# A change to a kernel

A Trainium2 kernel in Tile. Each change is traced through the code before it is run; then its result is given, and at the end why.

## The inputs

From the reference program:

~~~python
kernel_name = 'mk_gnn_preln_d1_gnn_r8_e6f850'
def setup_inputs(seed: int=0):
    np.random.seed(seed)
    _w = jnp.asarray
    def _rec_inputs():
        import jax
        import jax.numpy as jnp
        _gk = jax.random.key(seed)
        x = -0.000202 + 1 * jax.random.normal(jax.random.fold_in(_gk, 1), (12500, 128), jnp.float32)
        _s = jax.random.randint(jax.random.fold_in(_gk, 2), (200000,), 0, 12500, jnp.int32)
        _d = jax.random.randint(jax.random.fold_in(_gk, 3), (200000,), 0, 12500, jnp.int32)
        _loop = jnp.arange(12500, dtype=jnp.int32)
        src = jnp.concatenate([_s, _d, _loop])
        dst = jnp.concatenate([_d, _s, _loop])
        _o = jnp.argsort(dst, stable=True)
        src = src[_o]
        dst = dst[_o]
        edge_attr_20 = -8.62073e-06 + 0.999901 * jax.random.normal(jax.random.fold_in(_gk, 12), (412500, 20), jnp.float32)
        edge_weight = jax.random.uniform(jax.random.fold_in(_gk, 13), (412500,), jnp.float32, 0.0, 0.999999)
        return (x, src, dst, edge_attr_20, edge_weight)
    x, src, dst, edge_attr_20, edge_weight = _rec_inputs()
    def _L0_gnn_setup():
        import jax, jax.numpy as jnp
        import numpy as np
        N_ATOMS = 6250
        N_EDGES = 200000
        N_ATOM_BASIS = 128
        N_RBF = 20
        N_FILTERS = 128
        LOG2 = 0.6931471805599453
        def ssp(x):
            return jax.nn.softplus(x) - LOG2
        key = jax.random.key(seed)
        ks = jax.random.split(key, 16)
        x = jax.random.normal(ks[0], (N_ATOMS, N_ATOM_BASIS), dtype=jnp.float32)
        f_ij = jax.random.normal(ks[1], (N_EDGES, N_RBF), dtype=jnp.float32)
        rcut_ij = jax.random.uniform(ks[2], (N_EDGES,), dtype=jnp.float32)
        idx_i = jnp.sort(jax.random.randint(ks[3], (N_EDGES,), 0, N_ATOMS))
        idx_j = jax.random.randint(ks[4], (N_EDGES,), 0, N_ATOMS)
        s = lambda fi: 1.0 / np.sqrt(fi)
        W_in2f = jax.random.normal(ks[5], (N_ATOM_BASIS, N_FILTERS), dtype=jnp.float32) * s(N_ATOM_BASIS)
        W_f1 = jax.random.normal(ks[6], (N_RBF, N_FILTERS), dtype=jnp.float32) * s(N_RBF)
        b_f1 = jnp.zeros((N_FILTERS,), dtype=jnp.float32)
        W_f2 = jax.random.normal(ks[7], (N_FILTERS, N_FILTERS), dtype=jnp.float32) * s(N_FILTERS)
        b_f2 = jnp.zeros((N_FILTERS,), dtype=jnp.float32)
        W_o1 = jax.random.normal(ks[8], (N_FILTERS, N_ATOM_BASIS), dtype=jnp.float32) * s(N_FILTERS)
        b_o1 = jnp.zeros((N_ATOM_BASIS,), dtype=jnp.float32)
        W_o2 = jax.random.normal(ks[9], (N_ATOM_BASIS, N_ATOM_BASIS), dtype=jnp.float32) * s(N_ATOM_BASIS)
        b_o2 = jnp.zeros((N_ATOM_BASIS,), dtype=jnp.float32)
        return {'x': x, 'f_ij': f_ij, 'rcut_ij': rcut_ij, 'idx_i': idx_i, 'idx_j': idx_j, 'W_in2f': W_in2f, 'W_f1': W_f1, 'b_f1': b_f1, 'W_f2': W_f2, 'b_f2': b_f2, 'W_o1': W_o1, 'b_o1': b_o1, 'W_o2': W_o2, 'b_o2': b_o2}
    _L0_gnn_all = _L0_gnn_setup()
    _L0_gnn_in = {k: v for k, v in _L0_gnn_all.items() if k in ('W_in2f', 'W_f1', 'b_f1', 'W_f2', 'b_f2', 'W_o1', 'b_o1', 'W_o2', 'b_o2')}
    del _L0_gnn_all
    return {'x': x, 'src': src, 'dst': dst, 'edge_attr_20': edge_attr_20, 'edge_weight': edge_weight, 'L0_gnn_W_in2f': _L0_gnn_in['W_in2f'], 'L0_gnn_W_f1': _L0_gnn_in['W_f1'], 'L0_gnn_b_f1': _L0_gnn_in['b_f1'], 'L0_gnn_W_f2': _L0_gnn_in['W_f2'], 'L0_gnn_b_f2': _L0_gnn_in['b_f2'], 'L0_gnn_W_o1': _L0_gnn_in['W_o1'], 'L0_gnn_b_o1': _L0_gnn_in['b_o1'], 'L0_gnn_W_o2': _L0_gnn_in['W_o2'], 'L0_gnn_b_o2': _L0_gnn_in['b_o2']}
~~~

## The kernel

This version passes the check below. Parts that the changes do not touch are left out, as marked.

~~~python
from contextlib import ExitStack
import concourse.bass as bass
import concourse.tile as tile
from concourse import mybir
from concourse.ap import dram_disjoint_views
from concourse.masks import make_identity
from concourse._compat import with_exitstack
F32 = mybir.dt.float32
BF16 = mybir.dt.bfloat16
F16 = mybir.dt.float16
I32 = mybir.dt.int32
AF = mybir.ActivationFunctionType
ALU = mybir.AluOpType
PSUM = bass.MemoryType.PSUM
P = 128
TG = 16
CH = 512
NCHUNK = TG * P // CH
QT = CH // P
SEGS = (64, 56, 32, 24, 14, 12)
RW = P + 1
VIEWS = 16
BG = 8
ZR = 8
ZN = 4
WR = 32
UT = 6
BIG = float(1 << 11)
EPS = 1e-5
FIRST = 64
NEAR = 2 * P
def ceil_div(a, b):
    return -(-a // b)
@with_exitstack
def gnn_kernel(
# ... lines 36 to 52 left out
    out: bass.AP,
    n_edges: int,
):
    nc = tc.nc
    N, D = x.shape
    NG, _, RBF, _ = f_t.shape
    NT = NG * TG
    assert D == P and src_t.shape == (P, NT)
    NTILE = ceil_div(N, P)
    SUMT = ceil_div(N + P, P)
    parts = next(n for n in range(3, SUMT + 1) if SUMT % n == 0)
    const = ctx.enter_context(tc.tile_pool(name="const", bufs=1))
    NBLK = NTILE
    NFLAG = 6 * len(SEGS) + 9
    QB = QT * NBLK
    assert sum(SEGS) == NG
    NCH = ceil_div(n_edges, CH)
    class Segment:
        def __init__(self, k):
            self.g0 = sum(SEGS[:k])
            self.c0 = self.g0 * NCHUNK
            self.c1 = min((self.g0 + SEGS[k]) * NCHUNK, NCH)
            own = [c * CH * N // n_edges for c in (self.c0, self.c1)]
            self.b0 = max(0, own[0] - P // 2) // (P * BG) * BG
            self.b1 = min(NBLK, ceil_div(own[1] + P // 2, P * BG) * BG)
            mean = (SEGS[k] * TG * P - (own[1] - own[0])) / QT * P / N
            self.T = int(ceil_div(2 * (2 * mean + 4 * (2 * mean) ** 0.5), P))
            def low(m):
                return max(0, int(m - 5 * m ** 0.5)) // ZR * ZR
            self.low = low(mean)
            self.low_last = low(mean * (N % P or P) / P)
            self.rows = self.row(NBLK)
            self.table = tc.dram_tile([self.rows, RW], F32, name=f"slots{k}")
            self.views = dram_disjoint_views(self.table[:, :], VIEWS + 1)
            self.clears = []
            self.cleared = self.c0 + (self.c1 - self.c0) // 2 if k == 0 else self.c0
        def tiles(self, b):
            return self.T + (self.b0 <= b < self.b1)
        def row(self, b):
            return (b * self.T + min(max(b - self.b0, 0), self.b1 - self.b0)) * P
    def sbuf(name, shape, dtype=F32):
        return const.tile(shape, dtype, name=name)
    def spread(t, n):
        return t[:, None, :].to_broadcast([t.shape[0], n, P])
    QN = QT * P
    NQ = ceil_div(N, QN)
    NC = NG * NCHUNK
    NPART = ceil_div(NC, P)
    WP = 3 * WR
# ... lines 102 to 112 left out
    win, wf1, wf2, wo1, wo2 = (sbuf(n, [P, P]) for n in ("win", "wf1", "wf2", "wo1", "wo2"))
    bf1, nbf1, bo1 = (sbuf(n, [P, 1]) for n in ("bf1", "nbf1", "bo1"))
    bf2, bo2 = (sbuf(n, [P, P]) for n in ("bf2", "bo2"))
    before = sbuf("before", [P, P])
# ... lines 117 to 119 left out
    flag = sbuf("flag", [1, 1], I32)
    after = sbuf("after", [P, P], F16)
# ... lines 122 to 127 left out
    bad = sbuf("bad", [1, NFLAG])
# ... lines 129 to 133 left out
    segs = [Segment(k) for k in range(len(SEGS))]
    ln = ctx.enter_context(tc.tile_pool(name="ln", bufs=2))
    state = ctx.enter_context(tc.tile_pool(name="state", bufs=1))
    early_room = state.tile([P, NTILE * P], F32, name="early_room", tag="agg")
# ... lines 138 to 144 left out
    def early_row(k):
        return early_room[0:1, rows_at + k * NC:rows_at + (k + 1) * NC]
    first = early_row(0).bitcast(I32)
    base, last_w, strays, kept_in = (early_row(k) for k in range(1, 5))
    def load_x(q):
        n = min(QT, NTILE - q * QT)
        full = min(n, N // P - q * QT)
        xb = ln.tile([P, QT, P], F32, name="xb")
        if full < n:
            nc.vector.memset(xb[:, full:n, :], 0.0)
            nc.sync.dma_start(xb[:N % P, full, :], x[q * QN + full * P:N, :])
        if full:
            nc.sync.dma_start(xb[:, :full, :], x[q * QN:q * QN + full * P, :]
                              .rearrange("(c p) f -> p c f", p=P))
        return xb
    def first_load(i):
        h = heads[i]
        nc.sync.dma_start(first[:, h], dst_c[h, 0:1].rearrange("c o -> o c"))
    def bounds(i):
        h = heads[i]
        c0 = h.start
        while c0 < h.stop:
            t = table_of[c0]
            c1 = next((c for c in range(c0, h.stop) if table_of[c] != t), h.stop)
            nc.gpsimd.memset(base[:, c0:c1], float(tables[t][0]))
            nc.gpsimd.memset(last_w[:, c0:c1], float(tables[t][1] - WR))
            c0 = c1
    def shift(i):
        h = heads[i]
        nc.vector.tensor_sub(strays[:, h], first[:, h], base[:, h])
        nc.vector.tensor_scalar(kept_in[:, h], strays[:, h], 0.0, None, op0=ALU.max)
        nc.vector.tensor_tensor(kept_in[:, h], kept_in[:, h], last_w[:, h], op=ALU.min)
        nc.vector.tensor_copy(shifts[i], kept_in[:, h])
        nc.vector.tensor_tensor(strays[:, h], strays[:, h], kept_in[:, h], op=ALU.not_equal)
        nc.vector.tensor_reduce(bad[:, NFLAG - 1 - i:NFLAG - i], strays[:, h],
                                axis=mybir.AxisListType.X, op=ALU.max)
    def part_load(k):
        c0, n = parts_c[k]
        nc.sync.dma_start(dc[k][:n, :], dst_c[c0:c0 + n, :])
    def relative(k):
        n = parts_c[k][1]
        d0 = ln.tile([P, 1], F32, name="d0")
        nc.vector.tensor_copy(d0[:n, :], dc[k][:n, 0:1])
        nc.vector.tensor_scalar(rel[:n, k, :], dc[k][:n, :], d0[:n, :], None, op0=ALU.subtract)
    def rel_store(k):
        c0, n = parts_c[k]
        nc.sync.dma_start(rel_d[c0:c0 + n, :], rel[:n, k, :])
    def ranges(psum):
        ends = ln.tile([P, 2, NPART], F32, name="ends", bufs=1)
# ... lines 194 to 200 left out
        worst = ln.tile([P, 1], F32, name="worst_rel", bufs=1)
        nc.vector.tensor_reduce(worst, ends, axis=mybir.AxisListType.XY, op=ALU.max)
        nbad = psum.tile([P, QT, P], F32, name="nbad", tag="acc")[:1, 0, :1]
        nc.tensor.matmul(nbad, worst, ones, start=True, stop=True)
# ... lines 205 to 243 left out
        nc.vector.scalar_tensor_tensor(after, ident, BIG, after, op0=ALU.mult, op1=ALU.add)
        nc.vector.tensor_scalar(rest_of, after, -1.0, 1.0, op0=ALU.mult, op1=ALU.add)
    def biases(psum):
        nc.vector.tensor_scalar(nbf1, bf1, -1.0, None, op0=ALU.mult)
        left = ln.tile([1, P], F32, name="bf2_left", bufs=1)
        b12 = psum.tile([P, QT, P], F32, name="b12", tag="acc")[0:1, 0, :]
        nc.tensor.matmul(b12, bf1, wf2, start=True, stop=True)
        nc.vector.tensor_add(left, b12, bf2[0:1, :])
        for k in range(3):
            part = ln.tile([1, P], BF16, name="bf2_part", bufs=3)
            nc.vector.tensor_copy(part, left)
            if k < 2:
                nc.vector.tensor_sub(left, left, part)
            nc.sync.dma_start(bf2_p[k:k + 1, :], part)
    def late_loads():
        nc.sync.dma_start(wo1, w_o1)
        nc.sync.dma_start(wo2, w_o2)
        nc.sync.dma_start(bo1, b_o1[:, None])
        nc.sync.dma_start(bo2, b_o2[None, :].to_broadcast([P, P]))
    early = {}
    def make_h(q, psum):
        n = min(QT, NTILE - q * QT)
        xb = early.pop(q, None)
        if xb is None:
            xb = load_x(q)
            for _ in range(3):
                yield
        st = ln.tile([P, QT, 6], F32, name="st")
        mv = ln.tile([P, QT, 2], F32, name="mv")
# ... lines 273 to 275 left out
        rs = ln.tile([P, QT], F32, name="rs")
        nc.scalar.activation(rs[:, :n], mv[:, :n, 1], AF.Ln, bias=eps)
        nc.scalar.activation(rs[:, :n], rs[:, :n], AF.Exp, scale=-0.5)
        yield
        ve = ln.tile([P, QT], F32, name="ve")
        nc.vector.tensor_scalar(ve[:, :n], mv[:, :n, 1], EPS, -0.5, op0=ALU.add, op1=ALU.mult)
        r2 = ln.tile([P, QT], F32, name="r2")
        nc.vector.tensor_mul(r2[:, :n], rs[:, :n], rs[:, :n])
        nc.vector.tensor_mul(r2[:, :n], r2[:, :n], ve[:, :n])
        nc.vector.scalar_tensor_tensor(rs[:, :n], r2[:, :n], 1.5, rs[:, :n],
                                       op0=ALU.add, op1=ALU.mult)
        for i in range(n):
            nc.vector.tensor_scalar(xb[:, i, :], xb[:, i, :], mv[:, i, 0:1], rs[:, i:i + 1],
                                    op0=ALU.subtract, op1=ALU.mult)
        yield
        xps = psum.tile([P, QT, P], F32, name="xps", tag="acc")
        for i in range(n):
            nc.tensor.transpose(xps[:, i, :], xb[:, i, :], ident)
        xT = ln.tile([P, QT, P], F32, name="xT")
        nc.scalar.activation(xT[:, :n, :], xps[:, :n, :], AF.Relu)
        yield
        hps = psum.tile([P, QT, P], F32, name="hps", tag="acc")
        for i in range(n):
            nc.tensor.matmul(hps[:, i, :], xT[:, i, :], win, start=True, stop=True)
        hb = ln.tile([P, QT, 3, P], BF16, name="hb")
        nc.scalar.activation(hb[:, :n, 0, :], hps[:, :n, :], AF.Copy)
        yield
        left = ln.tile([P, QT, P], F32, name="left")
        nc.vector.tensor_sub(left[:, :n, :], hps[:, :n, :], hb[:, :n, 0, :])
        nc.scalar.activation(hb[:, :n, 1, :], left[:, :n, :], AF.Copy)
        yield
        nc.vector.tensor_sub(hb[:, :n, 2, :], left[:, :n, :], hb[:, :n, 1, :])
        for (b, rows), table in zip(tables, h3_t):
            lo = max(0, b - q * QN) // P
            hi = min(n, (b + rows - q * QN) // P)
            if lo < hi:
                r = q * QN + lo * P - b
                nc.sync.dma_start(
                    table[r:r + (hi - lo) * P, :].rearrange("(c p) f -> p c f", p=P),
                    hb[:, lo:hi, :, :].rearrange("p c k f -> p c (k f)"))
                if b + rows == QN:
                    yield
            if q == NQ - 1:
                for r in range(NTILE * P - b, rows, P):
                    if r >= 0:
                        nc.sync.dma_start(table[r:r + P, :], none)
        nc.sync.dma_start(
            h3[q * QN:q * QN + n * P, :].rearrange("(c p) f -> p c f", p=P),
            hb[:, :n, :, :].rearrange("p c k f -> p c (k f)"))
        yield
    def softplus_parts(a, r, z, bias):
        nc.scalar.activation(a, z, AF.Abs, bias=bias)
        nc.scalar.activation(r, z, AF.Relu, bias=bias)
    def softplus_end(a, r):
        nc.scalar.activation(a, a, AF.Exp, scale=-1.0)
        nc.scalar.activation(a, a, AF.Ln, bias=half, scale=0.5)
        nc.vector.tensor_add(r, r, a)
    def finish(t0, n, sT, edge, quad, psum):
        n0 = t0 * P
        full = min(n, N // P - t0)
        rest = N - n0 - full * P if full < n else 0
        xo = quad.tile([P, QT, P], F32, name="xo")
        pieces = []
        if full:
            pieces.append((P, slice(0, full), slice(n0, n0 + full * P)))
        if rest:
            pieces.append((rest, slice(full, n), slice(n0 + full * P, N)))
        for p, cs, rows in pieces:
            nc.scalar.dma_start(xo[:p, cs, :], x[rows, :].rearrange("(c p) f -> p c f", p=p))
        z = psum.tile([P, 2, CH], F32, name="z_out", tag="z")[:, 0, :n * P]
        nc.tensor.matmul(z, wo1, sT, start=True, stop=True)
        a = edge.tile([P, QT, P], F32, name="a_out")
        r = edge.tile([P, QT, P], F32, name="r_out")
        a_n = a[:, :n, :].rearrange("p c f -> p (c f)")
        r_n = r[:, :n, :].rearrange("p c f -> p (c f)")
        softplus_parts(a_n, r_n, z, bo1)
        softplus_end(a_n, r_n)
        v = psum.tile([P, QT, P], F32, name="v_out", tag="v", bufs=3)
        for i in range(n):
            nc.tensor.matmul(v[:, i, :], r[:, i, :], wo2, start=True, stop=True)
        for p, cs, rows in pieces:
            xi = xo[:p, cs, :]
            nc.vector.tensor_add(xi, xi, spread(bo2[:p, :], xi.shape[1]))
            nc.vector.tensor_add(xi, xi, v[:p, cs, :])
            nc.sync.dma_start(out[rows, :].rearrange("(c p) f -> p c f", p=p), xi)
    def anyway(edge, quad, psum):
        none = edge.tile([P, SUMT // parts * P], F32, name="none", bufs=1)
        nc.vector.memset(none, 0.0)
        rows = sums[:, :].rearrange("(p a c) f -> a p (c f)", p=P, a=parts)
        for a in range(parts):
            nc.sync.dma_start(rows[a], none)
        with tc.For_i(0, NG, 1) as g:
            f = edge.tile([P, CH], F32, name="f")
            for j in range(NCHUNK):
                nc.sync.dma_start(f[32 * j:32 * j + RBF, :],
                                  f_t[bass.ds(g, 1), j].rearrange("b k n -> k (b n)"))
            ends = []
            for name, t in (("src", src_t), ("dst", dst_t)):
                e = edge.tile([P, TG], I32, name=name)
                nc.sync.dma_start(e, t[:, bass.ds(g * TG, TG)])
                ends.append(e)
            rcut = edge.tile([P, TG], F32, name="rcut")
            nc.sync.dma_start(rcut, rcut_t[:, bass.ds(g * TG, TG)])
            src = edge.tile([P, TG], F32, name="src_f")
            nc.vector.tensor_copy(src, ends[0])
            a = edge.tile([P, NCHUNK, CH], F32, name="a")
            r = edge.tile([P, NCHUNK, CH], F32, name="r")
            for c in range(NCHUNK):
                z = psum.tile([P, 2, CH], F32, name="z")[:, 0, :]
                nc.tensor.matmul(z, wf1[32 * c:32 * c + RBF, :], f[32 * c:32 * c + RBF, :],
                                 start=True, stop=True)
                softplus_parts(a[:, c, :], r[:, c, :], z, bf1)
            softplus_end(a, r)
            count = edge.tile([P, TG], F32, name="count")
            other = edge.tile([P, TG], F32, name="other")
            row = edge.tile([P, TG], I32, name="row")
            for t in range(TG):
                c, i = divmod(t, QT)
                nodes = psum.tile([P, P], F32, name="nodes")
                nc.tensor.transpose(nodes, src[:, t:t + 1].to_broadcast([P, P]), ident)
                same = quad.tile([P, P], F32, name="same")
                nc.vector.tensor_scalar(same, nodes, src[:, t:t + 1], rcut[:, t:t + 1],
                                        op0=ALU.is_equal, op1=ALU.mult)
                mark = quad.tile([P, P], F32, name="mark")
# ... lines 400 to 403 left out
                nc.vector.tensor_scalar(other[:, one], src[:, one], -1.0, spare,
                                        op0=ALU.mult, op1=ALU.add)
                nc.vector.scalar_tensor_tensor(other[:, one], count[:, one], 0.0, other[:, one],
                                               op0=ALU.is_gt, op1=ALU.mult)
                nc.vector.tensor_add(row[:, one], other[:, one], src[:, one])
                near = quad.tile([P, 3, P], BF16, name="near")
                nc.gpsimd.indirect_dma_start(
                    out=near.rearrange("p k f -> p (k f)"), out_offset=None, in_=h3[:, :],
                    in_offset=bass.IndirectOffsetOnAxis(ap=ends[1][:, one], axis=0))
                v = psum.tile([P, P], F32, name="v", bufs=3)
                nc.tensor.matmul(v, r[:, c, i * P:(i + 1) * P], wf2, start=True, stop=True)
                hg = quad.tile([P, P], F32, name="hg")
                nc.vector.tensor_add(hg, near[:, 1, :], near[:, 2, :])
                nc.vector.tensor_add(hg, hg, near[:, 0, :])
                m = quad.tile([P, P], F32, name="m")
                nc.vector.tensor_add(m, v, bf2)
                nc.vector.tensor_mul(m, m, hg)
                acc = psum.tile([P, P], F32, name="acc")
                nc.tensor.matmul(acc, same, m, start=True, stop=True)
                o = quad.tile([P, P], F32, name="o")
                nc.scalar.activation(o, acc, AF.Copy)
                nc.gpsimd.indirect_dma_start(
                    out=sums[:, :], out_offset=bass.IndirectOffsetOnAxis(ap=row[:, one], axis=0),
                    in_=o, in_offset=None, compute_op=ALU.add)
        for t0 in range(0, NTILE, QT):
            n = min(QT, NTILE - t0)
            o = quad.tile([P, QT, P], F32, name="s_out")
            nc.sync.dma_start(o[:, :n, :], sums[t0 * P:(t0 + n) * P, :].rearrange("(c p) f -> p c f", p=P))
            tps = psum.tile([P, QT, P], F32, name="t_out", tag="nodes")
            for i in range(n):
                nc.tensor.transpose(tps[:, i, :], o[:, i, :], ident)
            sT = quad.tile([P, QT, P], F32, name="sT")
            nc.scalar.activation(sT[:, :n, :], tps[:, :n, :], AF.Copy)
            finish(t0, n, sT[:, :n, :].rearrange("p c f -> p (c f)"), edge, quad, psum)
    with tc.tile_pool(name="edge", bufs=2) as edge, tc.tile_pool(
        name="quad", bufs=3
    ) as quad, tc.tile_pool(name="psum", bufs=1, space=PSUM) as psum, tc.tile_pool(name="state_ps", bufs=1, space=PSUM) as state_ps:
        NB = 2
        SB = 8
        kept = {}
        free = state_ps.tile([P, CH], F32, name="free")[:, :QB]
        free_v = free.rearrange("p (t b) -> p t b", b=NBLK)
        count_ps = state_ps.tile([P, P], F32, name="count_ps")
        def clear(seg):
            todo = []
            def put(b, e, low):
                half = seg.tiles(b) * P // 2
                v = seg.views[VIEWS][seg.row(b):seg.row(e), :].rearrange(
                    "(r c) f -> r (c f)", c=half)
                for q in range(0, 2 * (e - b), P):
                    n = min(P, 2 * (e - b) - q)
                    for r in range(low, half - low, ZN * ZR):
                        w = min(ZN * ZR, half - low - r)
                        todo.append((
                            v[q:q + n, r * RW:(r + w) * RW].rearrange("r (k f) -> r k f", f=ZR * RW),
                            zero[:n, None, :].to_broadcast([n, w // ZR, ZR * RW])))
            full = (NBLK - 1) // BG * BG
            for b, e in ((0, seg.b0), (seg.b0, min(seg.b1, full)), (seg.b1, full)):
                if b < e:
                    put(b, e, seg.low)
            for b in range(full, NBLK):
                low = seg.low if b < NBLK - 1 else seg.low_last
                half = seg.tiles(b) * P // 2
                n = (half - 2 * low) // ZR
                for r in range(2):
                    r0 = seg.row(b) + r * half + low
                    todo.append((seg.views[VIEWS][r0:r0 + n * ZR, :]
                                 .rearrange("(q c) f -> q (c f)", c=ZR), zero[:n, :]))
            return todo
        class Group:
            def __init__(self, g):
                self.g = g
                self.seg = next(s for s in segs if s.g0 * NCHUNK <= g * NCHUNK < s.c1)
                self.n = min(NCHUNK, NCH - g * NCHUNK)
                if g % NB == 0:
                    f = edge.tile([P, NB, CH], F32, name="f")
                    for j in range(NCHUNK):
                        nc.sync.dma_start(f[32 * j:32 * j + RBF, :, :],
                                          f_t[g:g + NB, j].rearrange("b k n -> k b n"))
                    kept["f"] = f
                self.f = kept["f"][:, g % NB, :]
                i = g - self.seg.g0
                if i % SB == 0:
                    w = min(SB, ceil_div(self.seg.c1, NCHUNK) - g) * TG
                    cols = slice(g * TG, g * TG + w)
                    src_i = edge.tile([P, SB * TG], I32, name="src_i")
                    nc.sync.dma_start(src_i[:, :w], src_t[:, cols])
                    rcut = edge.tile([P, SB * TG], F32, name="rcut")
                    nc.sync.dma_start(rcut[:, :w], rcut_t[:, cols])
                    kept["cols"] = [w, src_i, rcut]
                self.cols = kept["cols"]
                self.at = slice(i % SB * TG, (i % SB + 1) * TG)
                if g == 0:
                    rel_store(0)
                self.rel = edge.tile([WP, NCHUNK, CH], BF16, name="rel", bufs=4)
# ... lines 499 to 503 left out
            def rows(self, c):
                k = self.g * NCHUNK + c
                t = table_of[k]
                i = int(k >= FIRST)
                at = k - heads[i].start
                self.near[c] = edge.tile([WP, P], BF16, name="near", bufs=8)
                start = nc.sync.value_load(shifts[i][0:1, at:at + 1], min_val=0,
                                           max_val=tables[t][1] - WR)
                nc.sync.dma_start(self.near[c], h3_t[t][bass.ds(start, WR), :]
                                  .rearrange("r (k f) -> (r k) f", f=P))
            def columns(self):
                if len(self.cols) == 3:
                    w, src_i, _ = self.cols
                    part = edge.tile([P, SB * TG], I32, name="part")
                    nc.vector.tensor_scalar(part[:, :w], src_i[:, :w], 7, None,
                                            op0=ALU.logical_shift_right)
                    blk = edge.tile([P, SB * TG], F32, name="blk")
# ... lines 521 to 523 left out
                    place = edge.tile([P, SB * TG], F32, name="place")
                    nc.vector.tensor_copy(place[:, :w], src_i[:, :w])
                    seg = self.seg
                    row = edge.tile([P, 2, SB * TG], F32, name="row_of")
# ... lines 528 to 536 left out
                    start = edge.tile([P, SB * TG], F32, name="start")
# ... lines 538 to 548 left out
            def hidden(self, c):
                z = psum.tile([P, 2, CH], F32, name="z")
                for k in range(2):
                    rows = slice(32 * (c + k), 32 * (c + k) + RBF)
                    nc.tensor.matmul(z[:, k, :], wf1[rows, :], self.f[rows, :],
                                     start=True, stop=True)
                a = quad.tile([P, 2, CH], F32, name="a", bufs=2)
                nc.scalar.activation(a, z, AF.Abs, bias=bf1)
                nc.scalar.activation(a, a, AF.Exp, scale=-1.0)
                self.pair[c] = z, a
            def hidden_log(self, c):
                _, a = self.pair[c]
                nc.scalar.activation(a, a, AF.Ln, bias=half, scale=0.5)
            def hidden_end(self, c):
                z, a = self.pair[c]
                r = quad.tile([P, 2, CH], F32, name="r")
                nc.vector.scalar_tensor_tensor(r, z, nbf1, a, op0=ALU.max, op1=ALU.add)
                self.pair[c] = r
            def blocks(self, c):
                inb = quad.tile([P, QT, NBLK], F16, name="inb")
                nc.vector.tensor_tensor(
                    inb, count_ps[:, None, :NBLK].to_broadcast([P, QT, NBLK]),
                    self.blk[:, c * QT:(c + 1) * QT, None].to_broadcast([P, QT, NBLK]),
                    op=ALU.is_equal)
                self.inb[c] = inb.rearrange("p t b -> p (t b)")
            def rank(self, c):
                seg = self.seg
                if c == 0:
                    self.top = edge.tile([P, TG], F32, name="top")
                    self.slot = edge.tile([P, TG], I32, name="slot", bufs=4)
# ... lines 579 to 614 left out
            def pass_on(self):
                nc.tensor.matmul(free, rest_of, kept["inb"], start=False, stop=False,
                                 skip_group_check=True)
            def used(self):
                used = state.tile([1, QT, NBLK], F32, name="used")
                nc.vector.tensor_copy(used.rearrange("p t b -> p (t b)"), free[0:1, :])
                return used
            def limit(self, k, op, bound, used):
                ext = state.tile([1, 1], F32, name="ext")
                nc.vector.tensor_reduce(ext, used, axis=mybir.AxisListType.XY,
                                        op=ALU.max if op == ALU.is_gt else ALU.min)
                nc.vector.tensor_scalar(bad[:, k:k + 1], ext, float(bound), None, op0=op)
            def window(self, c):
                at = quad.tile([WP, CH], BF16, name="at")
                nc.vector.tensor_tensor(at, self.rel[:, c, :], prow, op=ALU.is_equal)
                self.pick = at
            def picked(self, c, at):
                ps = psum.tile([P, QT, P], F32, name="picked", tag="v", bufs=3)
                near = self.near.pop(c)
                for i in range(QT):
                    nc.tensor.matmul(ps[:, i, :], at[:, i * P:(i + 1) * P], near,
                                     start=True, stop=True)
                hg = quad.tile([P, QT, P], F32, name="hg", bufs=2)
                for i in range(QT):
                    j = c * QT + i
                    nc.scalar.activation(hg[:, i, :], ps[:, i, :], AF.Copy,
                                         scale=self.rcut[:, j:j + 1])
                return hg
            def value(self, c):
                v = psum.tile([P, QT, P], F32, name="v", bufs=3)
                nc.tensor.matmul(v.rearrange("p t f -> p (t f)"), ones_b[:3, :], spread(bf2_p, QT),
                                 start=True, stop=False, skip_group_check=True)
                r = self.pair[c // 2 * 2][:, c % 2, :]
                for i in range(QT):
                    nc.tensor.matmul(v[:, i, :], r[:, i * P:(i + 1) * P], wf2,
                                     start=False, stop=True, skip_group_check=True)
                return v
            def message(self, c, v, hg):
                if c % 2 == 0:
                    kept["o"] = quad.tile([P, 2 * QT, RW], F32, name="o", bufs=4)
                    w = min(2, self.n - c) * QT
                    nc.vector.tensor_copy(kept["o"][:, :w, P], self.place[:, c * QT:c * QT + w])
                o = kept["o"][:, c % 2 * QT:(c % 2 + 1) * QT, :]
                nc.vector.tensor_mul(o[:, :, :P], v, hg)
                views = self.seg.views
                for i in range(QT):
                    j = c * QT + i
                    put = nc.gpsimd.indirect_dma_start(
                        out=views[j % VIEWS],
                        out_offset=bass.IndirectOffsetOnAxis(ap=self.slot[:, j:j + 1], axis=0),
                        in_=o[:, i, :],
                        in_offset=None,
                    )
                    if i == 0 and self.g * NCHUNK + c == self.seg.cleared:
                        for name in self.seg.clears:
                            tc.add_manual_dep(
                                put.ins, name,
                                mybir.DependencyInfo(mybir.DependencyClass.Sync,
                                                     mybir.DependencyReason.DATA),
                                reason="cleared slots")
        class Collect:
            def __init__(self, seg):
                self.seg = seg
                self.units = []
                b = 0
                while b < NBLK:
                    T = seg.tiles(b)
                    n = next(n for n in (4, 2, 1) if n == 1 or n * T <= UT and b % n == 0
                             and b + n <= NBLK and seg.tiles(b + n - 1) == T)
                    k = ceil_div(T, UT)
                    cuts = [T * i // k for i in range(k + 1)]
                    self.units += [(b, n, t0, t1 - t0) for t0, t1 in zip(cuts, cuts[1:])]
                    b += n
                self.m, self.to, self.acc, self.done, self.kept = {}, {}, {}, [], []
            def load(self, u):
                if u >= len(self.units):
                    return
                b, nb, t0, nt = self.units[u]
                T, r = self.seg.tiles(b), self.seg.row(b)
                m = edge.tile([P, UT, RW], F32, name="m", bufs=5)
                nc.sync.dma_start(
                    m[:, :nb * nt, :].rearrange("p (b t) f -> p b (t f)", b=nb),
                    self.seg.table[r:r + nb * T * P, :]
                    .rearrange("(b p t) f -> p b t f", p=P, t=T)[:, :, t0:t0 + nt, :]
                    .rearrange("p b t f -> p b (t f)"))
                self.m[u] = m
            def compare(self, u):
                _, nb, _, nt = self.units[u]
                n = nb * nt
                to = edge.tile([P, UT, P], F32, name="to", bufs=3)
                nc.vector.tensor_tensor(to[:, :n, :], count_ps[:, None, :].to_broadcast([P, n, P]),
                                        self.m[u][:, :n, P:].to_broadcast([P, n, P]),
                                        op=ALU.is_equal)
                self.to[u] = to
            def add(self, u):
                b0, nb, t0, nt = self.units[u]
                m, to = self.m.pop(u), self.to.pop(u)
                for j in range(nb * nt):
                    b, t = b0 + j // nt, t0 + j % nt
                    i = b % QT
                    if i == 0 and t == 0:
                        self.acc[b // QT] = psum.tile([P, QT, P], F32, name="acc")
                    nc.tensor.matmul(self.acc[b // QT][:, i, :], m[:, j, :P], to[:, j, :],
                                     start=t == 0, stop=t == self.seg.tiles(b) - 1)
                    if t == self.seg.tiles(b) - 1 and (i == QT - 1 or b == NBLK - 1):
                        self.done.append(b)
                        self.keep()
            def keep(self):
                for b in self.done:
                    b0 = b // QT * QT
                    acc = self.acc.pop(b // QT)
                    if "agg" not in kept:
                        kept["agg"] = state.tile([P, NBLK, P], F32, name="agg")
                    sums_b = kept["agg"][:, b0:b + 1, :]
                    if self.seg is segs[0]:
                        nc.scalar.activation(sums_b, acc[:, :b + 1 - b0, :], AF.Copy)
                    else:
                        nc.vector.tensor_add(sums_b, sums_b, acc[:, :b + 1 - b0, :])
                    self.kept.append((b0, b + 1 - b0, sums_b.rearrange("p c f -> p (c f)")))
                self.done = []
        groups = {}
        LG, LW, LR, LZ = 12, 6, 6, 4
        def of(k):
            return groups[k // NCHUNK], k % NCHUNK
        hgs, ats, vs = {}, {}, {}
        summed = []
        def step(k, units=()):
            def has(j):
                return 0 <= j < NCH
            j = k + LG
            if has(j) and j % NCHUNK == 0:
                groups[j // NCHUNK] = Group(j // NCHUNK)
            if has(k + LW):
                g, c = of(k + LW)
                g.rows(c)
            for c, u in units:
                c.load(u + AHEAD)
            j = k + LR + 1
            if has(j):
                g, c = of(j)
                if c == 0:
                    g.columns()
                g.blocks(c)
            j = k + LZ - 2
            if has(j) and j % 2 == 0:
                g, c = of(j)
                g.hidden_end(c)
            if has(k + 2):
                g, c = of(k + 2)
                g.window(c)
                ats[k + 2] = g.pick
            if has(k):
                g, c = of(k)
                g.message(c, vs.pop(k), hgs.pop(k))
            if has(k + 1):
                g, c = of(k + 1)
                vs[k + 1] = g.value(c)
            if has(k + 1):
                g, c = of(k + 1)
                hgs[k + 1] = g.picked(c, ats.pop(k + 1))
            for c, u in units:
                c.compare(u)
            j = k + LR
            if has(j):
                g, c = of(j)
                g.rank(c)
            j = k + LZ
            if has(j) and j % 2 == 0:
                g, c = of(j)
                g.hidden(c)
            j = k + LZ - 1
            if has(j) and j % 2 == 0:
                g, c = of(j)
                g.hidden_log(c)
            for c, u in units:
                if summed:
                    summed[0].add(summed[1])
                summed[:] = c, u
            j = k + LR
            if has(j):
                g, c = of(j)
                g.rank_end(c)
        zeros = {}
        units = {}
        collects = [Collect(seg) for seg in segs]
        AHEAD = 3
        seg = segs[0]
        todo = clear(seg)
        for i, d in enumerate(todo):
            zeros.setdefault(i * (seg.cleared - 20) // len(todo), []).append((seg, d))
        todo = clear(segs[1])
        for i, d in enumerate(todo):
            zeros.setdefault(seg.cleared + i * (seg.c1 - 10 - seg.cleared) // len(todo),
                             []).append((segs[1], d))
        todo = [(seg, d) for seg in segs[2:] for d in clear(seg)]
        for i, d in enumerate(todo):
            zeros.setdefault(segs[0].cleared + i * (segs[2].c0 - 10 - segs[0].cleared)
                             // len(todo), []).append(d)
        at = [seg.c1 + 9 for seg in segs[:-1]]
        work = [sum(seg.tiles(b) for b in range(NBLK)) for seg in segs[:-1]]
        end = NCH + 6
        rate = {}
        while len(rate) < len(at):
            n = len(at) - len(rate)
            j = max(range(n), key=lambda j: sum(work[j:n]) / (end - at[j]))
            for i in range(j, n):
                rate[i] = sum(work[j:n]) / (end - at[j])
            end = at[j]
        pos = 0.0
        for i, c in enumerate(collects[:-1]):
            for u, (_, nb, _, nt) in enumerate(c.units):
                pos = max(pos, at[i])
                units.setdefault(int(pos), []).append((c, u))
                pos += nb * nt / rate[i]
        def rest():
            first_load(1)
            part_load(1)
            late_loads()
            for _ in range(3):
                yield
            shift(1)
            for k in range(1, NPART):
                relative(k)
                if k + 1 < NPART:
                    part_load(k + 1)
                yield
                yield
                rel_store(k)
                for _ in range(4):
                    yield
            yield from ranges(psum)
        def side():
            h = []
            for i in range(1000):
                if i % 9 == 0 and 2 + i // 9 < NQ:
                    h.append(make_h(2 + i // 9, psum))
                if i == 5:
                    h.append(rest())
                for m in list(h):
                    if next(m, 1):
                        h.remove(m)
                if not h and i > 5:
                    return
                yield
        with tc.manual_schedule():
            constants()
            nc.scalar.activation(count_ps, places, AF.Copy)
            h = [make_h(q, psum) for q in range(2)]
            next(h[0])
            relative(0)
            shift(0)
            next(h[0])
            next(h[0])
            aside = side()
            start = {-9: (1, 0), -7: (2, 0), -6: (0, 1), -5: (1, 1)}
            start |= {k: (0, 1) for k in range(-4, 1)}
            for k in range(-LG, max(NCH, max(units) + 1)):
                for seg, d in zeros.get(k, ()):
                    seg.clears.append(nc.sync.dma_start(*d).ins.name)
                now = units.get(k, ())
                for c, u in now:
                    if u == 0:
                        for i in range(AHEAD):
                            c.load(i)
                step(k, now)
                if k == -LG:
                    early[1] = load_x(1)
                for m, n in zip(h, start.get(k, (0, 0))):
                    for _ in range(n):
                        next(m, None)
                if k == -6:
                    biases(psum)
                if k >= 0:
                    next(aside, None)
            summed[0].add(summed[1])
        last = collects[-1]
        for u in range(len(last.units)):
            last.load(u)
            last.compare(u)
            last.add(u)
            for done in last.kept:
                finish(*done, edge, quad, psum)
            last.kept = []
        worst = state.tile([1, 1], F32, name="worst")
        nc.vector.tensor_reduce(worst, bad, axis=mybir.AxisListType.X, op=ALU.max)
        nc.vector.tensor_copy(flag, worst)
    missed = nc.values_load(flag[0:1, 0:1], min_val=0, max_val=P)
    with tc.If(missed > 0):
        with tc.tile_pool(name="any_e", bufs=2) as edge, tc.tile_pool(
            name="any_q", bufs=2
        ) as quad, tc.tile_pool(name="any_ps", bufs=1, space=PSUM) as psum:
            anyway(edge, quad, psum)
_WEIGHTS = ["W_in2f", "W_f1", "b_f1", "W_f2", "b_f2", "W_o1", "b_o1", "W_o2", "b_o2"]
def kernel(**inputs):
    import numpy as np
# ... lines 910 to 916 left out
    def padded(a, spread=0):
        more = np.arange(pad, dtype=a.dtype) * spread % x.shape[0]
        return np.concatenate([np.asarray(a), more.astype(a.dtype)])
    def by_partition(a):
        return np.ascontiguousarray(a.reshape(-1, P).T)
    dst = np.pad(np.asarray(inputs["dst"]), (0, pad), mode="edge")
    f_t = np.pad(edge_attr, ((0, pad), (0, 0)))
    f_t = f_t.reshape(-1, NCHUNK, CH, n_rbf).transpose(0, 1, 3, 2)
    arrays = {
        "x": x,
        "src_t": by_partition(padded(inputs["src"], P)),
        "dst_t": by_partition(dst),
        "dst_c": dst.reshape(-1, CH),
        "rcut_t": by_partition(padded(inputs["edge_weight"])),
        "f_t": np.ascontiguousarray(f_t),
# ... lines 932 to 935 left out
    args = [
        nc.dram_tensor(f"in_{k}", a.shape, mybir.dt.from_np(a.dtype), kind="ExternalInput").ap()
        for k, a in arrays.items()
    ]
    args.append(nc.dram_tensor("out_0", x.shape, F32, kind="ExternalOutput").ap())
    with tile.TileContext(nc) as tc:
        gnn_kernel(tc, *args, n_edges)
    r = run_bass_kernel_spmd(nc, [{f"in_{k}": a for k, a in arrays.items()}], core_ids=[0])
    return r.results[0]["out_0"]
~~~

## The check

Each version is built for the chip and then run in the instruction-level simulator with its race detector on. The run must end, and the outputs must be finite and agree with the reference within bounds. A version can fail by a data race, a semaphore race, a deadlock, NaN or inf, wrong values, a read of memory that it has not written, or a refusal by the build. The simulator fills memory that was never written with NaN and refuses most reads of bytes that still belong to an earlier tile. Tile gives a tile its slot at its first write; tiles of one tag take their slots in the order in which the code first writes them, while other ready work may be reordered; a deadlock over slots is found when the kernel is built. The race detector takes semaphore waits and drains, with what follows from them, as order. Queue order serves between TensorE's matmuls and transposes, except in the row-tile case below; on another engine it does not order a compute instruction's write after an earlier compute instruction's read, whatever the distance. It also counts as data races, when nothing orders them, two engines on one PSUM bank and 32-partition quadrant, reads included; two matmuls from different row tiles of one tiling mode into one bank and quadrant; and two Pool instructions in which different Q7 cores both read or both write the same 16 partitions, the cores being counted from each operand's start partition. A wait on an engine's compute instruction covers its earlier compute instructions. Most reads of SBUF or PSUM bytes last written under another tensor's name are refused, padding included.

## Change 1, to the kernel above

~~~diff
--- before.py
+++ after.py
@@ -17,12 +17,12 @@
 CH = 512
 NCHUNK = TG * P // CH
 QT = CH // P
-SEGS = (64, 56, 32, 24, 14, 12)
+SEGS = (68, 52, 30, 14, 14, 8, 8, 8)
 RW = P + 1
 VIEWS = 16
 BG = 8
 ZR = 8
-ZN = 4
+ZN = 1
 WR = 32
 UT = 6
 BIG = float(1 << 11)
@@ -327,35 +327,43 @@
         nc.scalar.activation(a, z, AF.Abs, bias=bias)
         nc.scalar.activation(r, z, AF.Relu, bias=bias)
     def softplus_end(a, r):
+        softplus_logs(a)
+        nc.vector.tensor_add(r, r, a)
+    def softplus_logs(a):
         nc.scalar.activation(a, a, AF.Exp, scale=-1.0)
         nc.scalar.activation(a, a, AF.Ln, bias=half, scale=0.5)
-        nc.vector.tensor_add(r, r, a)
-    def finish(t0, n, sT, edge, quad, psum):
+    def finish(t0, n, sT, quad, psum):
         n0 = t0 * P
         full = min(n, N // P - t0)
         rest = N - n0 - full * P if full < n else 0
-        xo = quad.tile([P, QT, P], F32, name="xo")
+        xo = quad.tile([P, QT, P], F32, name="xo", bufs=6)
         pieces = []
         if full:
             pieces.append((P, slice(0, full), slice(n0, n0 + full * P)))
         if rest:
             pieces.append((rest, slice(full, n), slice(n0 + full * P, N)))
         for p, cs, rows in pieces:
-            nc.scalar.dma_start(xo[:p, cs, :], x[rows, :].rearrange("(c p) f -> p c f", p=p))
-        z = psum.tile([P, 2, CH], F32, name="z_out", tag="z")[:, 0, :n * P]
-        nc.tensor.matmul(z, wo1, sT, start=True, stop=True)
-        a = edge.tile([P, QT, P], F32, name="a_out")
-        r = edge.tile([P, QT, P], F32, name="r_out")
-        a_n = a[:, :n, :].rearrange("p c f -> p (c f)")
-        r_n = r[:, :n, :].rearrange("p c f -> p (c f)")
-        softplus_parts(a_n, r_n, z, bo1)
-        softplus_end(a_n, r_n)
-        v = psum.tile([P, QT, P], F32, name="v_out", tag="v", bufs=3)
-        for i in range(n):
-            nc.tensor.matmul(v[:, i, :], r[:, i, :], wo2, start=True, stop=True)
+            nc.sync.dma_start(xo[:p, cs, :], x[rows, :].rearrange("(c p) f -> p c f", p=p))
+        yield
         for p, cs, rows in pieces:
             xi = xo[:p, cs, :]
             nc.vector.tensor_add(xi, xi, spread(bo2[:p, :], xi.shape[1]))
+        yield
+        z = psum.tile([P, 2, CH], F32, name="z_out", tag="z")[:, 0, :n * P]
+        nc.tensor.matmul(z, wo1, sT, start=True, stop=True)
+        a_n = quad.tile([P, 2, CH], F32, name="a_out", tag="a", bufs=2)[:, 0, :n * P]
+        r_n = quad.tile([P, 2, CH], F32, name="r_out", tag="r", bufs=3)[:, 0, :n * P]
+        softplus_parts(a_n, r_n, z, bo1)
+        softplus_logs(a_n)
+        yield
+        nc.vector.tensor_add(r_n, r_n, a_n)
+        yield
+        v = psum.tile([P, QT, P], F32, name="v_out", tag="v", bufs=3)
+        for i in range(n):
+            nc.tensor.matmul(v[:, i, :], r_n[:, i * P:(i + 1) * P], wo2, start=True, stop=True)
+        yield
+        for p, cs, rows in pieces:
+            xi = xo[:p, cs, :]
             nc.vector.tensor_add(xi, xi, v[:p, cs, :])
             nc.sync.dma_start(out[rows, :].rearrange("(c p) f -> p c f", p=p), xi)
     def anyway(edge, quad, psum):
@@ -434,7 +442,8 @@
                 nc.tensor.transpose(tps[:, i, :], o[:, i, :], ident)
             sT = quad.tile([P, QT, P], F32, name="sT")
             nc.scalar.activation(sT[:, :n, :], tps[:, :n, :], AF.Copy)
-            finish(t0, n, sT[:, :n, :].rearrange("p c f -> p (c f)"), edge, quad, psum)
+            for _ in finish(t0, n, sT[:, :n, :].rearrange("p c f -> p (c f)"), quad, psum):
+                pass
     with tc.tile_pool(name="edge", bufs=2) as edge, tc.tile_pool(
         name="quad", bufs=3
     ) as quad, tc.tile_pool(name="psum", bufs=1, space=PSUM) as psum, tc.tile_pool(name="state_ps", bufs=1, space=PSUM) as state_ps:
@@ -718,7 +727,11 @@
                                      start=t == 0, stop=t == self.seg.tiles(b) - 1)
                     if t == self.seg.tiles(b) - 1 and (i == QT - 1 or b == NBLK - 1):
                         self.done.append(b)
-                        self.keep()
+                        owed.append(self)
+            def ends(self, u):
+                b0, nb, t0, nt = self.units[u]
+                b = b0 + nb - 1
+                return t0 + nt == self.seg.tiles(b) and (b % QT == QT - 1 or b == NBLK - 1)
             def keep(self):
                 for b in self.done:
                     b0 = b // QT * QT
@@ -738,6 +751,7 @@
             return groups[k // NCHUNK], k % NCHUNK
         hgs, ats, vs = {}, {}, {}
         summed = []
+        owed = []
         def step(k, units=()):
             def has(j):
                 return 0 <= j < NCH
@@ -766,6 +780,9 @@
             if has(k):
                 g, c = of(k)
                 g.message(c, vs.pop(k), hgs.pop(k))
+            for c in owed:
+                c.keep()
+            owed.clear()
             if has(k + 1):
                 g, c = of(k + 1)
                 vs[k + 1] = g.value(c)
@@ -798,18 +815,16 @@
         units = {}
         collects = [Collect(seg) for seg in segs]
         AHEAD = 3
-        seg = segs[0]
-        todo = clear(seg)
-        for i, d in enumerate(todo):
-            zeros.setdefault(i * (seg.cleared - 20) // len(todo), []).append((seg, d))
-        todo = clear(segs[1])
-        for i, d in enumerate(todo):
-            zeros.setdefault(seg.cleared + i * (seg.c1 - 10 - seg.cleared) // len(todo),
-                             []).append((segs[1], d))
-        todo = [(seg, d) for seg in segs[2:] for d in clear(seg)]
-        for i, d in enumerate(todo):
-            zeros.setdefault(segs[0].cleared + i * (segs[2].c0 - 10 - segs[0].cleared)
-                             // len(todo), []).append(d)
+        clears = [(seg, d) for seg in segs for d in clear(seg)]
+        due = [seg.cleared - 20 if seg is segs[0] else seg.c0 - 10 for seg in segs]
+        todo = [sum(seg is s for s, _ in clears) for seg in segs]
+        t0, i = 0, 0
+        while i < len(segs):
+            j = max(range(i, len(segs)), key=lambda j: sum(todo[i:j + 1]) / (due[j] - t0))
+            n = sum(todo[i:j + 1])
+            for m in range(n):
+                zeros.setdefault(t0 + m * (due[j] - t0) // n, []).append(clears.pop(0))
+            t0, i = due[j], j + 1
         at = [seg.c1 + 9 for seg in segs[:-1]]
         work = [sum(seg.tiles(b) for b in range(NBLK)) for seg in segs[:-1]]
         end = NCH + 6
@@ -821,11 +836,24 @@
                 rate[i] = sum(work[j:n]) / (end - at[j])
             end = at[j]
         pos = 0.0
+        todo = []
         for i, c in enumerate(collects[:-1]):
             for u, (_, nb, _, nt) in enumerate(c.units):
                 pos = max(pos, at[i])
-                units.setdefault(int(pos), []).append((c, u))
+                todo.append((int(pos), c, u))
                 pos += nb * nt / rate[i]
+        i, k = 0, todo[0][0]
+        units[k] = [todo[0][1:]]
+        while i < len(todo):
+            k += 1
+            while i < len(todo) and todo[i][0] < k:
+                if i + 1 < len(todo):
+                    units.setdefault(k, []).append(todo[i + 1][1:])
+                else:
+                    units.setdefault(k, [])
+                i += 1
+                if todo[i - 1][1].ends(todo[i - 1][2]):
+                    break
         def rest():
             first_load(1)
             part_load(1)
@@ -887,17 +915,47 @@
                 if k >= 0:
                     next(aside, None)
             summed[0].add(summed[1])
-        last = collects[-1]
-        for u in range(len(last.units)):
-            last.load(u)
-            last.compare(u)
-            last.add(u)
-            for done in last.kept:
-                finish(*done, edge, quad, psum)
-            last.kept = []
-        worst = state.tile([1, 1], F32, name="worst")
-        nc.vector.tensor_reduce(worst, bad, axis=mybir.AxisListType.X, op=ALU.max)
-        nc.vector.tensor_copy(flag, worst)
+            summed[0].keep()
+            worst = state.tile([1, 1], F32, name="worst")
+            nc.vector.tensor_reduce(worst, bad, axis=mybir.AxisListType.X, op=ALU.max)
+            nc.vector.tensor_copy(flag, worst)
+            last = collects[-1]
+            outs = []
+            for b in range(0, NBLK, QT):
+                n = min(QT, NBLK - b)
+                sT = kept["agg"][:, b:b + n, :].rearrange("p c f -> p (c f)")
+                outs.append(finish(b, n, sT, quad, psum))
+            def go(q):
+                if 0 <= q < NQ:
+                    next(outs[q], None)
+            go(0)
+            go(1)
+            for u in range(AHEAD):
+                last.load(u)
+            go(0)
+            last.compare(0)
+            q = 0
+            for u in range(len(last.units)):
+                last.load(u + AHEAD)
+                if u + 1 < len(last.units):
+                    last.compare(u + 1)
+                if last.kept:
+                    last.kept = []
+                    go(q - 4)
+                last.add(u)
+                if last.done:
+                    last.keep()
+                    go(q + 2)
+                    go(q + 1)
+                    go(q - 1)
+                    go(q - 2)
+                    go(q - 3)
+                    q += 1
+            for q in range(NQ, NQ + 5):
+                go(q - 4)
+                go(q - 1)
+                go(q - 2)
+                go(q - 3)
     missed = nc.values_load(flag[0:1, 0:1], min_val=0, max_val=P)
     with tc.If(missed > 0):
         with tc.tile_pool(name="any_e", bufs=2) as edge, tc.tile_pool(
~~~

### Trace

1. The hunks, in order.
- `SEGS` gets eight segments; this moves `c0`, `c1`, `T`, `NFLAG` and the DRAM tables `slots{k}`.
- `ZN = 1`: each clearing DMA in `put` covers 8 rows of each half block it spans.
- `softplus_logs` is split out of `softplus_end`.
- `finish` becomes a generator. `xo` gets `bufs=6` and loads on SP. `a_out` and `r_out` move to `quad` under tags "a" and "r". The `bo2` add moves ahead of the `z_out` matmul.
- `anyway` drains the generator.
- `add` calls `owed.append(self)` instead of `keep()`; `ends` is new.
- `owed` is a new list; `step` runs `keep()` for it after `message`. This concerns PSUM tag "acc".
- `zeros` is rebuilt from `clears` and `due`.
- `units` is rebuilt from `todo`, with a break on `ends`.
- The tail moves inside `tc.manual_schedule()` and interleaves the `finish` stages through `go`.

2. Segments. 68+52+30+14+14+8+8+8 = 202, the same as 64+56+32+24+14+12 = 202, so `assert sum(SEGS) == NG` holds. NCH = ceil(412500/512) = 806. The `c0` values are 0, 272, 480, 600, 656, 712, 744, 776, and the last `c1` is min(808, 806) = 806. NFLAG goes from 45 to 57, and `bad` is sized from it. The lines that fill `bad` are in `rank`, `rank_end` and `ranges`, which are left out. An 8-group segment equals `SB = 8`, so `w = min(SB, ...) * TG` stays within 128 columns.

3. Clears. Each entry of `clears` is `(seg, d)`, and `for seg, d in zeros.get(k, ())` unpacks it. In the old third loop `d` was itself such a pair, so the shape is unchanged. `due` is 116, 262, 470, 590, 646, 702, 734, 766. A run i..j is chosen as the steepest cumulative rate, so every earlier segment in the run is finished by its own `due`. All names are in `seg.clears` before `message` reaches `seg.cleared`, where `add_manual_dep` ties the first scatter to them. With `ZN = 1`, `w = min(8, half - low - r)`; `half` is a multiple of 64 and `low` a multiple of 8, so `w // ZR` = 1.

4. Unit schedule. `units[k0]` holds `todo[0]`. In each later step k, when `todo[i][0] < k`, `todo[i+1]` is appended; `todo[i]` is the unit that `add` handles first at that point, because `summed` lags by one. The break fires right after the added unit ends a group. So within one step no `add` follows an ending `add`, and each step closes at most one `acc`. A unit `todo[i+1]` can be placed at k = `todo[i][0]`+1, earlier than its own `pos`. Can that load a table before its scatters are traced? The segments' units run on from one another, except where `rate` changes at some `at[j]`. There the previous run ends just before `at[j]`, so the unit moves by about a step. `at = c1 + 9` and the last scatter is traced at k = c1−1, which leaves about ten steps of margin.

5. The slot of "acc". The pool `psum` has `bufs=1`, so there is one `acc` slot. An ending `add` at the bottom of step k leaves `acc` full. `keep()` in step k+1 reads it before that step's `add` writes a new `acc` tile, so the release precedes the next first write in program order. `make_h`, `biases` and `ranges` also take tag "acc". `side` starts `make_h(2 + i // 9)` up to q = 24 at i = 198, which ends near k = 210. The first unit is at `at[0]` = 281, so these users do not meet the collectors.

6. The last collected unit. It is appended at step K, and the next round sets `units[K+1] = []`. `summed[0].add(summed[1])` after the loop adds it, and `summed[0].keep()` empties `done`. `owed` keeps a stale entry that is never read. Is an earlier owed `keep` lost? The unit before it was added in step K, and step K+1 runs because `range` ends at `max(units) + 1`. Both evacuations happen.

7. Several units in one step. The breaks build a backlog, so a step may hold n units. All `compare` calls come before the `add` loop, and `to` has `bufs=3`, with one tile held by the pending unit. `m` has `bufs=5` against pending + current + `AHEAD` = 5 for one unit per step. With two units in a step, the sixth `m` load waits on SP for the pending unit's `add` at the bottom of that step. That `add` on TensorE follows `picked(k+1)`, whose `near` was loaded five steps earlier, so no cycle forms. For small segments: mean ≈ (16384−496)/4·128/12500 ≈ 40.7, T = ceil(2·(81+36)/128) = 2, giving two blocks and 4 tiles per unit. Work is roughly 1180+890+590+300+300+200+200 tiles plus extras, about 3700 over 531 steps, 7 tiles a step. For T = 2 that is close to two units a step, and every second unit ends a group, so a step holds two units. At most three `to` tiles are live, which fits `bufs=3`. For T = 3 (6 tiles a unit) the count is similar. A segment change loads three more `m` tiles at once; those wait on adds in the same way.

8. The tail's `go` counts. `finish` has six stages. For `outs[q]`, q ≥ 2: stage 1 at iteration q−2, stage 2 at q−1, stage 3 (`z_out` matmul reading `sT`) at q+1, stage 4 at q+2, stage 5 at q+3, stage 6 by `go(q - 4)` in the unit after iteration q+3. `outs[0]` gets two calls in the prologue. `outs[1]` gets one, then `go(q + 1)` at q = 0. In both, stage 3 comes at iteration q+1, after `last.keep()` has added group q into `agg`. NQ = 25. The closing loop at q = 25 gives stage 6 of 21, stage 3 of 24, stage 4 of 23 and stage 5 of 22; q = 28 gives stage 6 of 24. `outs[21]` had stage 5 at iteration 24, and `last.kept` is not consulted after the last unit, so nothing is doubled or skipped.

9. Tail slots. `xo` of group j lives from iteration j−2 until just after j+3. At iteration q, `go(q + 2)` finds q−3…q+1 live, plus the new one: six, equal to `bufs=6`. Tag "r": `r_out` lives from j+1 to j+3. `go(q - 1)` writes a new tile while q−2 and q−3 are live: three, matching the pool's default of 3. Tag "a": two live, `bufs=2`. Tag "z": written and read in stage 3. Tag "v": one of three. `to`: u and u+1. `m`: u…u+3, four of five.

10. Space and operands. `edge` loses `a_out` and `r_out`, 2 × 2 × 2 KiB = 8 KiB. `xo` grows from 3 to 6 tiles of 2 KiB, +6 KiB. The net change is −2 KiB. In `anyway`, `any_q` gains tags "a" and "r" (8 + 12 KiB) and 8 KiB of `xo`, after the main pools close; tag "a" of `edge` is in another pool. The last group has n = 2, `full` = 1, `rest` = 84, and every access to `xo` is `xo[:p, cs, :]`, which the load wrote. `bad` is reduced after the loop, when all `rank_end` calls are traced.

11. Weighing. No fault was found that is certain. The riskiest new access is the deferred read of the single `acc` bank. It is closed by `if todo[i - 1][1].ends(todo[i - 1][2]): break`, together with `keep()` standing ahead of the `add` loop. The residual risk is a slot deadlock at build time over `m` or `to` in crowded steps, then a slot overflow that sends the run through `anyway`. The forecast is a pass.

Verdict before the run: it passes the check (chance of passing: 70 in 100).

### Result

The version passed the check.

## Why change 1 passed

A near version read memory that it had not written, or went out of bounds:

~~~text
RuntimeError: Attempt to read data for sbuf tensor agg_18285 (id: 2271) accessed memory that's uninitialized
~~~

From that version to this one:

~~~diff
--- before.py
+++ after.py
@@ -728,4 +728,5 @@
                     if t == self.seg.tiles(b) - 1 and (i == QT - 1 or b == NBLK - 1):
                         self.done.append(b)
+                        owed.append(self)
             def ends(self, u):
                 b0, nb, t0, nt = self.units[u]
@@ -751,4 +752,5 @@
         hgs, ats, vs = {}, {}, {}
         summed = []
+        owed = []
         def step(k, units=()):
             def has(j):
@@ -779,6 +781,7 @@
                 g, c = of(k)
                 g.message(c, vs.pop(k), hgs.pop(k))
-            if summed:
-                summed[0].keep()
+            for c in owed:
+                c.keep()
+            owed.clear()
             if has(k + 1):
                 g, c = of(k + 1)
~~~

The fragile place is the deferred evacuation of `acc` at a change of segment. The rule comes from the code: `keep()` empties only its own `Collect`'s `done`, and only `segs[0]` writes `agg` by `AF.Copy`; later segments run `tensor_add(sums_b, sums_b, ...)` and read it.

At the bottom of `step`, `summed[0].add(summed[1])` is followed by `summed[:] = c, u`. The last unit of a segment is added only when the next segment's first unit arrives, so `summed[0]` then names the next `Collect`.

In the near version, `if summed: summed[0].keep()` in the following step found an empty `done`. With NBLK = ceil(12500/128) = 98, the group of blocks 96 and 97 was never kept for the first six segments, so the copy from `segs[0]` never wrote `agg[:, 96:98, :]`. The message names `agg_18285` but no instruction. The reader is likely the `tensor_add` in the `summed[0].keep()` after the loop, for the seventh segment. On a chip (not run) six segments' sums for those blocks would be missing.

The passing version has `owed.append(self)` in `add`, which records the `Collect` that closed the group. `for c in owed: c.keep()` evacuates that one before the next `add`.

The trace in hindsight. The forecast was right. Steps 4 to 6 decided it, but none followed `keep()` across a segment change, where `owed` and `summed[0]` name different collectors; step 6 tested for a lost `keep` only at the end.

Step 7 is false in its counts. "1180+890": T is 13 and 10, giving 1274 and 980. "about 3700": 3822 plus 152 extras is 3974. "7 tiles a step": `rate` is 1314/208 ≈ 6.3 for the first segment and 2660/323 ≈ 8.2 for the next six. Its bound "At most three `to` tiles are live" does not hold for the second segment: with T = 10 the units lie 5/8.2 ≈ 0.61 steps apart, the break at step 499 leaves three units for step 500, and with the pending unit four `to` tiles ask for three slots.

Step 2 is false in placing all the filling of `bad` in left-out lines: the printed `shift` writes `bad[:, NFLAG - 1 - i:NFLAG - i]` and the printed `limit` writes `bad[:, k:k + 1]`. The pass settles the build-time deadlock doubt over `m` and `to`. It does not show whether `anyway` ran.

To carry over. When an evacuation is deferred by a step in a pipeline fed by several collector objects, run the boundary between two of them by hand. Check that the deferred call reaches the object that closed the group, not the one now pending.
